# A change to a kernel

A Trainium2 kernel in raw Bass. Each change is traced through the code before it is run; then its result is given, and at the end why.

## The inputs

From the reference program:

~~~python
kernel_name = 'mk_vit_tower_cls_d2_tok_img768_r4_31c7b2'
~~~

The reference program's inputs, by name, type and shape:

~~~text
x: float32 [32, 3, 128, 128]
cls_tok: float32 [1, 1, 192]
L0_tok_a1_n1g: float32 [147]
L0_tok_a1_n1b: float32 [147]
L0_tok_a1_kqvw: float32 [147, 192]
L0_tok_a1_kqvb: float32 [192]
L0_tok_a1_projw: float32 [64, 64]
L0_tok_a1_projb: float32 [64]
L0_tok_a1_n2g: float32 [64]
L0_tok_a1_n2b: float32 [64]
L0_tok_a1_w1: float32 [64, 64]
L0_tok_a1_b1: float32 [64]
L0_tok_a1_w2: float32 [64, 64]
L0_tok_a1_b2: float32 [64]
L0_tok_a1_w: float32 [32, 64]
L0_tok_a2_n1g: float32 [576]
L0_tok_a2_n1b: float32 [576]
L0_tok_a2_kqvw: float32 [576, 192]
L0_tok_a2_kqvb: float32 [192]
L0_tok_a2_projw: float32 [64, 64]
L0_tok_a2_projb: float32 [64]
L0_tok_a2_n2g: float32 [64]
L0_tok_a2_n2b: float32 [64]
L0_tok_a2_w1: float32 [64, 64]
L0_tok_a2_b1: float32 [64]
L0_tok_a2_w2: float32 [64, 64]
L0_tok_a2_b2: float32 [64]
L0_tok_a2_w: float32 [32, 64]
L0_tok_proj_w: float32 [576, 192]
L0_tok_proj_b: float32 [192]
L0_attn_QW_w: float32 [192, 192]
L0_attn_QW_b: float32 [192]
L0_attn_KW_w: float32 [192, 192]
L0_attn_KW_b: float32 [192]
L0_attn_VW_w: float32 [192, 192]
L0_attn_VW_b: float32 [192]
L0_attn_OW_w: float32 [192, 192]
L0_attn_OW_b: float32 [192]
L0_ffn_ln1_g: float32 [192]
L0_ffn_ln1_b: float32 [192]
L0_ffn_qkv_w: float32 [576, 192]
L0_ffn_proj_w: float32 [192, 192]
L0_ffn_proj_b: float32 [192]
L0_ffn_ln2_g: float32 [192]
L0_ffn_ln2_b: float32 [192]
L0_ffn_gate_w: float32 [8, 192]
L0_ffn_gate_b: float32 [8]
L0_ffn_w1: float32 [8, 768, 192]
L0_ffn_b1: float32 [8, 768]
L0_ffn_w2: float32 [8, 192, 768]
L0_ffn_b2: float32 [8, 192]
L1_attn_A_w1: float32 [192, 384]
L1_attn_A_b1: float32 [384]
L1_attn_A_w2: float32 [384, 16]
L1_attn_A_b2: float32 [16]
L1_attn_B_w1: float32 [192, 384]
L1_attn_B_b1: float32 [384]
L1_attn_B_w2: float32 [384, 16]
L1_attn_B_b2: float32 [16]
L1_attn_C_w1: float32 [192, 384]
L1_attn_C_b1: float32 [384]
L1_attn_C_w2: float32 [384, 16]
L1_attn_C_b2: float32 [16]
L1_attn_d_w1: float32 [192, 192]
L1_attn_d_b1: float32 [192]
L1_attn_d_w2: float32 [192, 192]
L1_attn_d_b2: float32 [192]
L1_attn_D_param: float32 [192]
L1_attn_log_dt: float32 [192]
L1_ffn_Wg: float32 [8, 192]
L1_ffn_bg: float32 [8]
L1_ffn_W1: float32 [8, 469, 192]
L1_ffn_W2: float32 [8, 469, 192]
L1_ffn_W3: float32 [8, 192, 469]
~~~

## The kernel

This version passes the check below. Parts that the changes do not touch are left out, as marked.

~~~python
from contextlib import ExitStack
import concourse.bass as bass
from concourse import mybir
from concourse.alu_op_type import AluOpType as ALU
ACT = mybir.ActivationFunctionType
F32 = mybir.dt.float32
I32, U32 = mybir.dt.int32, mybir.dt.uint32
AX_X = mybir.AxisListType.X
PARTS = 128
BANK = 512
IMAGES, CHANNELS, SIDE = 32, 3, 128
EMB, FEATS = 64, 32
EPS = 1e-5
def dram(ap, offset, dims):
    return bass.AP(ap.tensor, offset, [list(d) for d in dims])
def spread(ap, axis, n):
    shape = list(ap.shape)
    return ap.unsqueeze(axis).broadcast_to(shape[:axis] + [n] + shape[axis:])
def wait(eng, sem, n):
    if not isinstance(n, int) or n > 0:
        eng.wait_ge(sem, n)
# ... lines 22 to 24 left out
    def sbuf(self, name, shape, dtype=F32):
        return self.ctx.enter_context(self.nc.sbuf_tensor(f"{self.name}_{name}", shape, dtype))
    def psum(self):
        return self.ctx.enter_context(self.nc.psum_tensor(f"{self.name}_psum", [PARTS, 8 * BANK], F32))
    def sem(self, name):
        return self.nc.alloc_semaphore(name=f"{self.name}_{name}")
# ... lines 31 to 39 left out
        self.zeros = st.sbuf("pad_zeros", [PARTS, PAD_COLS * 2])
# ... lines 41 to 77 left out
        st = Stage(nc, ctx, name)
        ps = st.psum()
        ident = st.sbuf("ident", [PARTS, PARTS])
# ... lines 81 to 91 left out
        X = [st.sbuf(f"X{p}", [PARTS, 21, 35] if first else [PARTS, 4, dim]) for p in range(2)]
# ... lines 93 to 181 left out
            def _(act):
                if first:
                    pad.inside(act, s_sent)
                    pad.edges(act)
                    pad.arrived(act)
                act.wait_ge(s_ready, 1)
                for i in range(early):
                    load(act, i, i)
            @block.gpsimd
            def _(pool):
                make_identity(nc, pool, ident, s_id)
# ... lines 193 to 251 left out
        stats = st.sbuf("stats", [PARTS, tiles, 1 if first else 2, 6])
# ... lines 253 to 274 left out
        G = st.sbuf("G", [PARTS, tiles // 2, PARTS])
# ... lines 276 to 293 left out
        def live(i):
            return 0 <= i < steps if isinstance(i, int) else True
        def schedule(eng, body):
            for t in range(6):
                body(t, t % 2)
            with eng.Fori(6, steps, 2) as t:
                body(t, 0)
                body(t + 1, 1)
            for t in range(steps, steps + 4):
                body(t, t % 2)
        block = ctx.enter_context(nc.Block())
# ... lines 305 to 326 left out
            def body(t, p):
                if live(t) and not (isinstance(t, int) and t < early):
                    load(sp, t, p)
                if isinstance(t, int) and t == 1:
                    border()
                if live(t - 4):
                    store(t - 4, p)
# ... lines 334 to 434 left out
            def finish(i, p):
                dve.wait_ge(s["m2"], i + 1)
                dve.wait_ge(s["yb"], i + 1)
                wait(dve, s["out%d" % p], twice(16 * out_dmas, i - 2, p))
                nc.vector.tensor_tensor(O[p][:].rearrange("p t e -> p (t e)"), bank(1, half), yb[:].rearrange("p t e -> p (t e)"),
                                        ALU.add).then_inc(s["fin"], 1)
# ... lines 441 to 449 left out
                    dve.sem_inc(s["gate"], 1)
# ... lines 451 to 455 left out
                    dve.sem_inc(s["gate"], 1)
# ... lines 457 to 631 left out
        st = Stage(nc, ctx, name)
        ps = st.psum()
        ident = st.sbuf("ident", [PARTS, PARTS])
# ... lines 635 to 643 left out
        X = [st.sbuf(f"X{p}", [PARTS, 21, 35]) for p in range(2)]
# ... lines 645 to 651 left out
        def copy(eng, i, p):
            eng.dma_start(dram(rows_c, i * IMG + 2 * LINE, [(SIDE, CHANNELS), (LINE, SIDE), (1, SIDE)]),
                          dram(image, i * (CHANNELS * SIDE * SIDE), [(SIDE * SIDE, CHANNELS), (SIDE, SIDE), (1, SIDE)])).then_inc(s["copied%d" % p], 16)
# ... lines 655 to 825 left out
        R = st.sbuf("R", [PARTS, tiles, SLOT])
        stats = st.sbuf("stats", [PARTS, tiles, 6])
# ... lines 828 to 847 left out
        G = st.sbuf("G", [PARTS, tiles // 2, PARTS])
# ... lines 849 to 862 left out
        def live(i):
            return 0 <= i < steps if isinstance(i, int) else True
        def schedule(eng, body, end=steps):
            for t in range(6):
                body(t, t % 2)
            with eng.Fori(6, end, 2) as t:
                body(t, 0)
                body(t + 1, 1)
            for t in range(end, steps + 4):
                body(t, t % 2)
        block = ctx.enter_context(nc.Block())
# ... lines 874 to 976 left out
            def finish(i, p):
                dve.wait_ge(s["m2"], i + 1)
                dve.wait_ge(s["yb"], i + 1)
                wait(dve, s["out%d" % p], twice(16 * OUT_DMAS, i - 2, p))
                nc.vector.tensor_tensor(O[p][:].rearrange("p t e -> p (t e)"), bank(1, half), yb[:].rearrange("p t e -> p (t e)"),
                                        ALU.add).then_inc(s["fin"], 1)
# ... lines 983 to 991 left out
                    dve.sem_inc(s["gate"], 1)
# ... lines 993 to 996 left out
                    dve.sem_inc(s["gate"], 1)
# ... lines 998 to 1157 left out
DIM, SEQ, HALF = 192, 65, 96
TOKENS = IMAGES * SEQ
TILE, NTILE = 104, 20
def project(nc, src, dst, w, b, cls):
    steps, dim, taps = IMAGES // 2, 576, 9
    ktiles = [(128 * k, 128) for k in range(4)] + [(512, 65)]
    with ExitStack() as ctx:
        st = Stage(nc, ctx, "proj")
        ps = st.psum()
        ident = st.sbuf("ident", [PARTS, PARTS])
        W = st.sbuf("W", [PARTS, 5, DIM])
        DEPTH = 4
        X = [st.sbuf(f"X{p}", [PARTS, dim + 1]) for p in range(DEPTH)]
        XT = st.sbuf("XT", [PARTS, 5, PARTS])
        O = [st.sbuf(f"O{p}", [PARTS, DIM]) for p in range(2)]
        s_w, s_id, s_ones, s_cls = st.sem("w"), st.sem("id"), st.sem("ones"), st.sem("cls")
        s_in = [st.sem(f"in{p}") for p in range(DEPTH)]
        s_out = [st.sem(f"out{p}") for p in range(2)]
        s_t, s_ts, s_t5, s_mm, s_o = st.sem("t"), st.sem("ts"), st.sem("t5"), st.sem("mm"), st.sem("o")
        block = ctx.enter_context(nc.Block())
# ... lines 1178 to 1202 left out
        def _(pool):
            make_identity(nc, pool, ident, s_id)
            for x in X:
                last = nc.gpsimd.memset(x[:, dim:], 1.0)
            last.then_inc(s_ones, 1)
# ... lines 1208 to 1229 left out
        def _(act):
            for i in range(steps):
                act.wait_ge(s_t, 5 * i + 4)
                nc.scalar.copy(XT[:, 0:4, :].rearrange("p k c -> p (k c)"), ps[:, 0:BANK]).then_inc(s_ts, 1)
        @block.vector
        def _(dve):
            for i in range(steps):
                dve.wait_ge(s_t, 5 * i + 5)
                nc.vector.tensor_copy(XT[0:EMB + 1, 4, :], ps[0:EMB + 1, BANK:BANK + PARTS]).then_inc(s_t5, 1)
                dve.wait_ge(s_mm, i + 1)
                wait(dve, s_out[i % 2], 16 * (i // 2))
                nc.vector.tensor_copy(O[i % 2][:], ps[:, (2 + i % 2) * BANK:(2 + i % 2) * BANK + DIM]).then_inc(s_o, 1)
# ... lines 1242 to 1253 left out
def attention(nc, name, src, raw, rows, known, stats, w, second):
    HG = 6
    with ExitStack() as ctx:
        st = Stage(nc, ctx, name)
        xT = st.sbuf("xT", [HALF + 1, 2, TOKENS])
        ident = st.sbuf("ident", [PARTS, PARTS])
# ... lines 1260 to 1265 left out
        with ExitStack() as ctx2:
# ... lines 1267 to 1275 left out
            COLS, NCH, WB = 416, 5, 4
# ... lines 1277 to 1394 left out
            def live(i):
                return 0 <= i < IMAGES if isinstance(i, int) else True
            def columns(i):
                return bass.ds(i * SEQ, SEQ)
# ... lines 1399 to 1497 left out
            def _(pe):
                for i in range(NTILE):
                    wait(pe, s_res, i - 7)
                    for kb in range(2):
                        last = nc.tensor.matmul(ps[0:TILE, (i % 8) * BANK:(i % 8) * BANK + DIM], oT[0:HALF + kb, kb, TILE * i:TILE * i + TILE],
                                                WT[0:HALF + kb, kb, 3, :], start=(kb == 0), stop=(kb == 1))
                    last.then_inc(s_pr, 1)
# ... lines 1505 to 1514 left out
STATE = 16
class NormedColumns:
    BANKS = 2
    PER = 4
    COPIES = 2 * (NTILE // PER)
    def __init__(self, nc, st, ps, src, rows, xT, ident, xn, affine=None, raw=None, known=None):
        self.nc, self.ps, self.src, self.rows, self.xT, self.ident, self.xn = nc, ps, src, rows, xT, ident, xn
        self.affine, self.raw, self.rounds = affine, raw, 2 if raw is not None else 1
        self.known = known
        self.stats = st.sbuf("norm_stats", [TILE, NTILE, 6]) if known is None or raw is not None else None
# ... lines 1525 to 1527 left out
        self.gb = st.sbuf("norm_gb", [HALF, 2, 2])
        self.loaded, self.gains, self.ident_done, self.consts, self.stat, self.moment, self.root, self.normed, self.in_psum, self.turned = (
            st.sem("norm_" + n) for n in ("loaded", "gains", "ident", "consts", "stat", "moment", "root", "normed", "in_psum", "turned"))
# ... lines 1531 to 1547 left out
        nc, rows, tmp = self.nc, self.rows, self.tmp
# ... lines 1549 to 1566 left out
    def turn(self, pe, then=None):
# ... lines 1568 to 1592 left out
def state_space(nc, name, rows, known, stats, gains, bandc, w):
    GROUP = 4 * SEQ
# ... lines 1595 to 1597 left out
    COLS = IMAGES * SPAN
    HCOLS = COLS // 2
    NCH = DIM // 8
    UNITS = 2 * NCH
    QUAD = 4 * SPAN
# ... lines 1603 to 1607 left out
    with ExitStack() as ctx:
        st = Stage(nc, ctx, name)
        ident = st.sbuf("ident", [PARTS, PARTS])
# ... lines 1611 to 1617 left out
        with ExitStack() as ctx2:
# ... lines 1619 to 1677 left out
            def _(pool):
# ... lines 1679 to 1682 left out
                for kb in range(2):
                    hot = EW[0:HALF, NCH // 2 * kb:NCH // 2 * (kb + 1), :].rearrange("p j (n r) -> p j n r", r=8)
                    nc.gpsimd.affine_select(out=hot, in_=hot, compare_op=ALU.not_equal, fill=-1.0, base=0,
                                            pattern=[[-8, NCH // 2], [0, STATE], [-1, 8]], channel_multiplier=1).then_inc(s_one, 1)
# ... lines 1687 to 1719 left out
            def l1(ft):
                return (PARTS * ft, PARTS) if ft < 9 else (9 * PARTS + HALF * (ft - 9), HALF)
            @block.tensor
            def _(pe):
# ... lines 1724 to 1741 left out
                for g in range(groups):
                    for ft in range(NL1):
                        c0, rows_ = l1(ft)
# ... lines 1745 to 1755 left out
            def _(act):
# ... lines 1757 to 1761 left out
                def evacuate2(g):
# ... lines 1763 to 1765 left out
                    for i, (_, slot, _) in enumerate(slots):
                        p = slice(32 * slot, 32 * slot + STATE)
                        got = ps[p, 4 * BANK:4 * BANK + GROUP].rearrange("p (i c) -> p i c", c=SEQ)
# ... lines 1769 to 1795 left out
        with ExitStack() as ctx2:
# ... lines 1797 to 1799 left out
            X = [s2.sbuf(f"X{p}", [PARTS, HCOLS]) for p in range(2)]
# ... lines 1801 to 1807 left out
            Y = [ps[:, (6 + p) * BANK:(6 + p) * BANK + QUAD] for p in range(2)]
# ... lines 1809 to 1831 left out
            def _(pool):
                pool.wait_ge(s_rep, 32)
                for n in range(UNITS):
                    _, _, cols = unit(n)
                    pool.wait_ge(s_scan, n + 1)
                    wait(pool, s_acc, n - 1)
                    nc.gpsimd.tensor_tensor(prod[n % 2][:], S[n % 2][:], crep[:, cols], ALU.mult).then_inc(s_prod, 1)
# ... lines 1839 to 1893 left out
            def _(pe):
                for i in range(NTILE):
                    wait(pe, s_res, i - 7)
                    for kb in range(2):
                        c = (i % 8) * BANK + HALF * kb
                        last = nc.tensor.transpose(ps[0:TILE, c:c + HALF], yT[:, kb, TILE * i:TILE * i + TILE], ident[0:HALF, 0:HALF])
                    last.then_inc(s_t, 1)
# ... lines 1901 to 1910 left out
EXPERTS = 8
def experts(nc, name, rows, base, h_out, known, stats, xs, ys, w, gated):
    slots = 1 if gated else 2
    ntiles = (slots * TOKENS + PARTS - 1) // PARTS + EXPERTS - 1
    ntiles += ntiles % 2
# ... lines 1916 to 1939 stand in the diff
            best = [s2.sbuf(f"best{k}", [TILE, NTILE]) for k in range(slots)]
            OH = [s2.sbuf(f"OH{k}", [TILE, NTILE, EXPERTS]) for k in range(slots)]
# ... lines 1942 to 1953 left out
            over = s2.sbuf("over", [TILE, EXPERTS, NTH])
            nt, ntin = s2.sbuf("nt", [TILE, EXPERTS]), s2.sbuf("ntin", [TILE, EXPERTS])
# ... lines 1956 to 1965 stand in the diff
            s_in = [s2.sem(f"in{p}") for p in range(2)]
            s_b, s_t, s_e, s_gate = s2.sem("b"), s2.sem("t"), s2.sem("e"), s2.sem("gate")
            whole = hidden // PARTS
# ... lines 1969 to 1992 left out
            def _(sp):
# ... lines 1994 to 1997 left out
                def body(e, p):
                    wait(sp, s_t, njobs * (e - 1))
                    sp.sem_inc(s_gate, 1)
                    for part in range(parts1):
                        frm = w["w1"][part]
                        sp.dma_start(raw1[p][:, part, 0:whole, :], dram(frm, e * (hidden * DIM), [(DIM, PARTS), (PARTS * DIM, whole), (1, DIM)])).then_inc(s_in[p], 16)
                        if left:
                            sp.dma_start(raw1[p][0:left, part, whole, :], dram(frm, e * (hidden * DIM) + whole * PARTS * DIM, [(DIM, left), (1, DIM)])).then_inc(s_in[p], 16)
                    sp.dma_start(raw2[p][:], dram(w["w2"], e * (hidden * DIM), [(hidden, HALF), (HALF * hidden, 2), (1, hidden)])).then_inc(s_in[p], 16)
                first_experts(body)
                if not gated:
# ... lines 2009 to 2025 stand in the diff
                nc.gpsimd.memset(ones[:], 1.0)
                pool.wait_ge(s_up, 1)
                nc.gpsimd.affine_select(out=upper[:], in_=upper[:], compare_op=ALU.is_gt, fill=0.0, base=0,
# ... lines 2029 to 2041 stand in the diff
                    pe.wait_ge(s_in[p], 16 * ndma * (e - p + 2) // 2 if isinstance(e, int) else (e - p) * (8 * ndma) + 16 * ndma)
                    for n, (kind, a, kb, ts) in enumerate(jobs):
# ... lines 2044 to 2049 left out
                        else:
                            c0, k = ts[0]
# ... lines 2052 to 2062 left out
                def logits(g):
# ... lines 2064 to 2068 left out
                    last.then_inc(s_lg, 1)
                norm.turn(pe, logits)
                def rank():
                    pe.wait_ge(s_oh, 1)
                    pe.wait_ge(s_up, 2)
                    pe.wait_ge(norm.turned, norm.COPIES)
                    flat = both[:].rearrange("p t e -> p (t e)")
# ... lines 2076 to 2081 stand in the diff
                def link(ins):
                    count[0] += 1
                    ins.then_inc(s_v, 1)
                    dve.wait_ge(s_v, count[0])
                dve.wait_ge(s_gt, 1)
                nc.vector.tensor_copy(GT[0:HALF, 0, :], ps[0:HALF, 0:EXPERTS])
                nc.vector.tensor_copy(GT[:, 1, :], ps[0:HALF + 1, EXPERTS:2 * EXPERTS]).then_inc(s_gts, 1)
                norm.normalise(dve)
                nc.vector.memset(chain0[:], 1.0)
                link(nc.vector.memset(start[:], 1.0))
                link(nc.vector.memset(chain0[:, :, 0:1], 0.0))
# ... lines 2093 to 2098 stand in the diff
                for k in range(slots):
                    link(nc.vector.reduce_max(best[k][:], L[:], axis=AX_X))
                    link(nc.vector.tensor_tensor(key[:], L[:], spread(best[k][:], 2, EXPERTS), ALU.is_equal))
# ... lines 2102 to 2122 left out
                link(nc.vector.tensor_tensor(place[:], spread(start[:], 1, NTILE), incl[:].rearrange("p e t -> p t e"), ALU.add))
                link(nc.vector.tensor_tensor(place[:], place[:], ps[0:TILE, BANK:BANK + NTILE * EXPERTS].rearrange("p (t e) -> p t e", e=EXPERTS), ALU.add))
# ... lines 2125 to 2136 stand in the diff
                    link(nc.vector.reciprocal(score[0][:], score[0][:]))
                    link(nc.vector.tensor_tensor(score[1][:], score[1][:], score[0][:], ALU.mult))
            @block.scalar
            def _(act):
                def body(e, p):
                    for n, (kind, a, kb, ts) in enumerate(jobs):
                        act.wait_ge(s_t, njobs * e + n + 1)
                        b = (3 + n % nbanks) * BANK
                        if kind == 1:
                            c0 = a * hidden + ts[0][0]
                            k = sum(x[1] for x in ts)
                            to = W1[0:HALF, kb, bass.ds(e, 1), c0:c0 + k].rearrange("p a c -> p (a c)")
                            nc.scalar.copy(to, ps[0:HALF, b:b + k]).then_inc(s_e, 1)
                        else:
                            k = ts[0][1]
                            to = W2[0:k, a, bass.ds(e, 1), :].rearrange("p a c -> p (a c)")
                            nc.scalar.copy(to, ps[0:k, b:b + DIM]).then_inc(s_e, 1)
                first_experts(body)
                norm.copy(act)
                other_experts(act, body)
# ... lines 2157 to 2222 stand in the diff
                        for f, (c0, k) in enumerate(fts):
# ... lines 2224 to 2355 stand in the diff
    def under(prefix, names):
        return {n: a[prefix + n] for n in names}
    xrows = scratch("xrows", [IMAGES, SIDE + 4, CHANNELS, SIDE])
    t1 = scratch("t1", [IMAGES, 33, 33, EMB])
    t2 = scratch("t2", [IMAGES, 17, 17, EMB])
# ... lines 2361 to 2368 stand in the diff
    second = {"w": {c: (a["L0_ffn_qkv_w"], DIM * i) for i, c in enumerate("qkv")}, "b": {"o": a["L0_ffn_proj_b"]},
              "lng": a["L0_ffn_ln1_g"], "lnb": a["L0_ffn_ln1_b"]}
# ... lines 2371 to 2403 left out
~~~

## The check

Each version is built for the chip and then run in the instruction-level simulator with its race detector on. The run must end, and the outputs must be finite and agree with the reference within bounds. A version can fail by a data race, a semaphore race, a deadlock, NaN or inf, wrong values, a read of memory that it has not written, or a refusal by the build. The simulator fills memory that was never written with NaN and refuses most reads of bytes that still belong to an earlier tile.

## Change 1, to the kernel above

~~~diff
--- before.py
+++ after.py
@@ -1916,24 +1916,27 @@
     hidden = 469 if gated else 768
     fts = [(c, min(PARTS, hidden - c)) for c in range(0, hidden, PARTS)]
     nft = len(fts)
-    wide = 2 * hidden if gated else hidden
-    cut = hidden if gated else hidden // 2
+    cut = hidden if gated else 384
+    direct = not gated
+    ROWS = 4096
+    XW = 2 * DIM if gated else DIM
     with ExitStack() as ctx:
         st = Stage(nc, ctx, name)
-        pos = [st.sbuf(f"pos{k}", [TILE, NTILE], U32) for k in range(slots)]
+        source = st.sbuf("source", [PARTS, ntiles], U32)
+        target = st.sbuf("target", [PARTS, ntiles], U32)
         score = [st.sbuf(f"score{k}", [TILE, NTILE]) for k in range(slots)]
         texp = st.sbuf("texp", [1, ntiles], I32)
         ident = st.sbuf("ident", [PARTS, PARTS])
-        W1 = st.sbuf("W1", [HALF + 1, 2, EXPERTS, wide])
+        W1 = st.sbuf("W1", [HALF + 1, 2, EXPERTS, 2 * cut])
         W2 = st.sbuf("W2", [PARTS, nft, EXPERTS, DIM])
         B2 = None if gated else st.sbuf("B2", [PARTS, EXPERTS, DIM])
         with ExitStack() as ctx2:
             s2 = Stage(nc, ctx2, name + "_route")
-            xT = s2.sbuf("xT", [HALF + 1, 2, TOKENS])
+            xT = s2.sbuf("xT", [TILE, 2, TOKENS])
             xn = s2.sbuf("xn", [TILE, NTILE, DIM])
             ps = s2.psum()
             norm = NormedColumns(nc, s2, ps, None, rows, xT, ident, xn, None if gated else (w["lng"], w["lnb"]), known=known)
-            zeros = s2.sbuf("zeros", [PARTS, 4 * DIM])
+            zeros = s2.sbuf("zeros", [1, XW])
             graw = s2.sbuf("graw", [EXPERTS, DIM + 1])
             GT = s2.sbuf("GT", [HALF + 1, 2, EXPERTS])
             L = s2.sbuf("L", [TILE, NTILE, EXPERTS])
@@ -1956,10 +1959,21 @@
             start = s2.sbuf("start", [TILE, EXPERTS])
             place = s2.sbuf("place", [TILE, NTILE, EXPERTS])
             pf = s2.sbuf("pf", [TILE, NTILE])
+            pos = s2.sbuf("pos", [TILE, NTILE], U32)
+            low_i, high_i = s2.sbuf("low_i", [TILE, NTILE], U32), s2.sbuf("high_i", [TILE, NTILE], U32)
+            low, high = s2.sbuf("low", [TILE, NTILE]), s2.sbuf("high", [TILE, NTILE])
+            lane_i, lane = s2.sbuf("lane_i", [TILE, PARTS], I32), s2.sbuf("lane", [TILE, PARTS])
+            tile_i, tile = s2.sbuf("tile_i", [TILE, ntiles], I32), s2.sbuf("tile", [TILE, ntiles])
+            token_i = [s2.sbuf(f"token_i{k}", [TILE, NTILE], I32) for k in range(slots)]
+            token = [s2.sbuf(f"token{k}", [TILE, NTILE]) for k in range(slots)]
+            flatT = xT[:].rearrange("p a c -> p (a c)")
+            inlane = [s2.sbuf("inlane", [TILE, NTILE, PARTS])[:], flatT[:, 0:NTILE * PARTS].rearrange("p (t l) -> p t l", l=PARTS)]
+            intile = [s2.sbuf(f"intile{k}", [TILE, NTILE, ntiles]) for k in range(slots)]
+            away = s2.sbuf("away", [PARTS, ntiles])
             tge = s2.sbuf("tge", [1, ntiles, EXPERTS])
             te = s2.sbuf("te", [1, ntiles])
-            s_g, s_fill, s_zero, s_gt, s_gts, s_lg, s_cst, s_v, s_oh, s_rank, s_pos, s_exp, s_sc, s_up = (
-                s2.sem(n) for n in ("g", "fill", "zero", "gt", "gts", "lg", "cst", "v", "oh", "rank", "pos", "exp", "sc", "up"))
+            s_g, s_keep, s_zero, s_gt, s_gts, s_lg, s_cst, s_v, s_oh, s_rank, s_slot, s_exp, s_inv, s_up = (
+                s2.sem(n) for n in ("g", "keep", "zero", "gt", "gts", "lg", "cst", "v", "oh", "rank", "slot", "exp", "inv", "up"))
             parts1 = 2 if gated else 1
             raw1 = [s2.sbuf(f"raw1{p}", [PARTS, parts1, nft, DIM]) for p in range(2)]
             raw2 = [s2.sbuf(f"raw2{p}", [HALF, 2, hidden]) for p in range(2)]
@@ -2009,17 +2023,24 @@
                     sp.dma_start(W1[HALF:HALF + 1, 1, :, :].rearrange("p e c -> p (e c)"), dram(w["b1"], 0, [(EXPERTS * hidden, 1), (1, EXPERTS * hidden)])).then_inc(s_b, 16)
                     sp.dma_start(B2[:].rearrange("p e c -> p (e c)"), dram(w["b2"], 0, [(0, PARTS), (1, EXPERTS * DIM)])).then_inc(s_b, 16)
                 sp.wait_ge(s_zero, 1)
-                for n in range(0, ntiles, 4):
-                    sp.dma_start(dram(xs, n * PARTS * DIM, [(4 * DIM, PARTS), (1, 4 * DIM)]), zeros[:]).then_inc(s_fill, 16)
+                sp.dma_start(dram(xs, 0, [(XW, 1), (1, XW)]), zeros[:]).then_inc(s_keep, 16)
+                sp.wait_ge(norm.normed, NTILE)
+                sp.dma_start(dram(xs, XW, [(XW, TILE), (TILE * XW, NTILE), (1, DIM)]), xn[:]).then_inc(s_keep, 16)
+                if gated:
+                    sp.dma_start(dram(xs, XW + DIM, [(XW, TILE), (TILE * XW, NTILE), (1, DIM)]), rows[:]).then_inc(s_keep, 16)
                 other_experts(sp, body)
                 if not gated:
                     sp.wait_ge(s_b, 32)
-                sp.wait_ge(s_fill, 16 * (ntiles // 4))
+                sp.wait_ge(s_keep, 48 if gated else 32)
             @block.gpsimd
             def _(pool):
                 norm.constants(pool)
                 nc.gpsimd.iota(order_i[:], pattern=[[-1, EXPERTS]], base=EXPERTS, channel_multiplier=0)
                 nc.gpsimd.iota(thr_i[:], pattern=[[PARTS, NTH]], base=0, channel_multiplier=0)
+                nc.gpsimd.iota(lane_i[:], pattern=[[1, PARTS]], base=0, channel_multiplier=0)
+                nc.gpsimd.iota(tile_i[:], pattern=[[1, ntiles]], base=0, channel_multiplier=0)
+                for k in range(slots):
+                    nc.gpsimd.iota(token_i[k][:], pattern=[[TILE, NTILE]], base=1 + ROWS * k, channel_multiplier=1)
                 nc.gpsimd.iota(tn_i[:], pattern=[[1, ntiles]], base=0, channel_multiplier=0).then_inc(s_cst, 1)
                 pool.wait_ge(s_cst, 1)
                 nc.gpsimd.memset(upper[:], 1.0).then_inc(s_up, 1)
@@ -2029,13 +2050,6 @@
                                         pattern=[[1, TILE]], channel_multiplier=-1).then_inc(s_up, 1)
                 nc.gpsimd.memset(zeros[:], 0.0).then_inc(s_zero, 1)
                 norm.roots(pool)
-                pool.wait_ge(s_fill, 16 * (ntiles // 4))
-                for k in range(slots):
-                    pool.wait_ge(s_pos, k + 1)
-                    for i in range(NTILE):
-                        nc.gpsimd.indirect_dma_start(out=xs, out_offset=bass.IndirectOffsetOnAxis(ap=pos[k][:, i:i + 1], axis=0),
-                                                     in_=xn[:, i, :], in_offset=None).then_inc(s_sc, 16)
-                pool.wait_ge(s_sc, 16 * NTILE * slots)
             @block.tensor
             def _(pe):
                 def body(e, p):
@@ -2076,6 +2090,12 @@
                     nc.tensor.matmul(ps[0:TILE, BANK:BANK + NTILE * EXPERTS], upper[:], flat, start=True, stop=True)
                     nc.tensor.matmul(ps[0:TILE, BANK + 256:BANK + 256 + NTILE * EXPERTS], ones[:], flat, start=True, stop=True).then_inc(s_rank, 1)
                 other_experts(pe, body, rank)
+                for k in range(slots):
+                    pe.wait_ge(s_slot, k + 1)
+                    for i in range(NTILE):
+                        last = nc.tensor.matmul(ps[:, 2 * BANK:2 * BANK + ntiles], inlane[k][:, i, :], intile[k][:, i, :],
+                                                start=(k == 0 and i == 0), stop=(k == slots - 1 and i == NTILE - 1))
+                last.then_inc(s_inv, 1)
             @block.vector
             def _(dve):
                 count = [0]
@@ -2093,6 +2113,12 @@
                 dve.wait_ge(s_cst, 1)
                 nc.vector.tensor_copy(order[:], order_i[:])
                 nc.vector.tensor_copy(thr[:], thr_i[:])
+                nc.vector.tensor_copy(lane[:], lane_i[:])
+                nc.vector.tensor_copy(tile[:], tile_i[:])
+                for k in range(slots):
+                    nc.vector.tensor_copy(token[k][:], token_i[k][:])
+                if base is not None:
+                    link(nc.vector.tensor_tensor(rows[:], rows[:], base[:], ALU.add))
                 link(nc.vector.tensor_copy(tn[:], tn_i[:]))
                 dve.wait_ge(s_lg, NTILE // norm.PER)
                 link(nc.vector.tensor_copy(L[:].rearrange("p t e -> p (t e)"), ps[0:TILE, 2 * EXPERTS:2 * EXPERTS + NTILE * EXPERTS]))
@@ -2125,12 +2151,28 @@
                 for k in range(slots):
                     link(nc.vector.tensor_tensor(key[:], place[:], OH[k][:], ALU.mult))
                     link(nc.vector.reduce_sum(pf[:], key[:], axis=AX_X))
-                    nc.vector.tensor_copy(pos[k][:], pf[:]).then_inc(s_pos, 1)
-                    dve.wait_ge(s_pos, k + 1)
+                    link(nc.vector.tensor_copy(pos[:], pf[:]))
+                    nc.vector.tensor_scalar(low_i[:], pos[:], PARTS - 1, None, ALU.bitwise_and)
+                    link(nc.vector.tensor_scalar(high_i[:], pos[:], 7, None, ALU.logical_shift_right))
+                    nc.vector.tensor_copy(low[:], low_i[:])
+                    link(nc.vector.tensor_copy(high[:], high_i[:]))
+                    link(nc.vector.tensor_tensor(intile[k][:], spread(high[:], 2, ntiles), spread(tile[:], 1, NTILE), ALU.is_equal))
+                    nc.vector.tensor_tensor(intile[k][:], intile[k][:], spread(token[k][:], 2, ntiles), ALU.mult)
+                    nc.vector.tensor_tensor(inlane[k], spread(low[:], 2, PARTS), spread(lane[:], 1, NTILE), ALU.is_equal).then_inc(s_slot, 1)
                 link(nc.vector.tensor_tensor(tge[:], spread(tn[:], 2, EXPERTS), spread(ntin[0:1, :], 1, ntiles), ALU.is_ge))
                 link(nc.vector.reduce_sum(te[:], tge[:], axis=AX_X))
                 link(nc.vector.tensor_scalar(te[:], te[:], float(EXPERTS - 1), None, ALU.min))
                 nc.vector.tensor_copy(texp[:], te[:])
+                dve.wait_ge(s_inv, 1)
+                got = ps[:, 2 * BANK:2 * BANK + ntiles]
+                if gated:
+                    nc.vector.tensor_copy(source[:], got)
+                    link(nc.vector.tensor_scalar(away[:], got, 0.0, float(ROWS), ALU.is_equal, ALU.mult))
+                    link(nc.vector.tensor_tensor(away[:], away[:], got, ALU.add))
+                    nc.vector.tensor_scalar(target[:], away[:], -1.0, None, ALU.add)
+                else:
+                    link(nc.vector.tensor_copy(target[:], got))
+                    nc.vector.tensor_scalar(source[:], target[:], ROWS - 1, None, ALU.bitwise_and)
                 if slots == 2:
                     dve.wait_ge(s_exp, 1)
                     link(nc.vector.tensor_scalar(score[0][:], score[1][:], 1.0, None, ALU.add))
@@ -2157,66 +2199,133 @@
                 if slots == 2:
                     act.wait_ge(s_rank, 1)
                     act.wait_ge(s_oh, 1)
-                    act.wait_ge(s_pos, 1)
+                    act.wait_ge(s_slot, 1)
                     nc.scalar.activation(score[1][:], score[1][:], ACT.Exp).then_inc(s_exp, 1)
         with ExitStack() as ctx2:
             s2 = Stage(nc, ctx2, name + "_tiles")
             ps = s2.psum()
-            X = [s2.sbuf(f"X{p}", [PARTS, DIM]) for p in range(2)]
-            XT = s2.sbuf("XT", [HALF + 1, 2, PARTS])
-            G = s2.sbuf("G", [PARTS, hidden])
+            RING = 4
+            X = [s2.sbuf(f"X{p}", [PARTS, XW]) for p in range(RING)]
+            XT = [s2.sbuf(f"XT{p}", [HALF + 1, 2, PARTS]) for p in range(2)]
+            GT = [s2.sbuf(f"GT{p}", [PARTS, nft, PARTS]) for p in range(2)]
+            mine = [s2.sbuf(f"mine{p}", [HALF + 1, 2, hidden]) for p in range(RING)] if direct else None
+            G = None if direct else s2.sbuf("G", [PARTS, hidden])
             act_out = s2.sbuf("act_out", [PARTS, hidden]) if gated else G
-            GT = s2.sbuf("GT", [PARTS, nft, PARTS])
             Y = [s2.sbuf(f"Y{p}", [PARTS, DIM]) for p in range(2)]
             gb = s2.sbuf("gb", [HALF, 2, 2])
-            s_in = [s2.sem(f"in{p}") for p in range(2)]
+            s_in = [s2.sem(f"in{p}") for p in range(RING)]
+            s_mine = [s2.sem(f"mine{p}") for p in range(RING)]
             s_out = [s2.sem(f"out{p}") for p in range(2)]
-            s_gb, s_xt, s_xts, s_l1, s_g1, s_g2, s_gt, s_gts, s_l2, s_y, s_gate = (
-                s2.sem(n) for n in ("gb", "xt", "xts", "l1", "g1", "g2", "gt", "gts", "l2", "y", "gate"))
+            s_gb, s_xt, s_xts, s_l1, s_g1, s_g2, s_gt, s_gts, s_l2, s_y = (
+                s2.sem(n) for n in ("gb", "xt", "xts", "l1", "g1", "g2", "gt", "gts", "l2", "y"))
             s_g = s_g2 if gated else s_g1
             gper = 1 if gated else 2
+            def turned(kb):
+                return ps[0:HALF, PARTS * kb:PARTS * kb + PARTS]
+            def across(f, n):
+                return ps[:, BANK + PARTS * f:BANK + PARTS * (f + n)]
+            def hid(c):
+                return ps[:, (3 + c) * BANK:(3 + c) * BANK + cut]
+            def hidT(p, f, n):
+                c = (1 + 2 * p) * BANK + PARTS * f
+                return ps[:, c:c + PARTS * n]
+            def made(p):
+                return ps[:, (5 + p) * BANK:(5 + p) * BANK + DIM]
             def live(i):
                 return 0 <= i < ntiles if isinstance(i, int) else True
             def schedule(eng, body):
-                for t in range(4):
-                    body(t, t % 2)
-                with eng.Fori(4, ntiles - 1, 2) as t:
-                    body(t, 0)
-                    body(t + 1, 1)
-                body(ntiles, 0)
-                body(ntiles + 1, 1)
-            def paired(each, i, p):
-                return each * (i - p + 2) // 2 if isinstance(i, int) else (i - p) * (each // 2) + each
+                for t in range(RING):
+                    body(t, t)
+                with eng.Fori(RING, ntiles - RING + 1, RING) as t:
+                    for n in range(RING):
+                        body(t + n, n)
+                for t in range(ntiles, ntiles + 2):
+                    body(t, t % RING)
+            def landed(t, n):
+                return 16 * (t // RING + 1) if isinstance(t, int) else (t - n) * (16 // RING) + 16
+            def expert(eng, i):
+                return eng.value_load(texp[0:1, i:i + 1] if isinstance(i, int) else texp[0:1, bass.ds(i, 1)], min_val=0, max_val=EXPERTS - 1)
             block = ctx2.enter_context(nc.Block())
-            @block.sync
-            def _(sp):
-                if not gated:
+            if not gated:
+                @block.sync
+                def _(sp):
                     with nc.allow_non_contiguous_dma(reason="columns of the norm's gain and bias"):
                         for n, m in enumerate(("lng", "lnb")):
                             for kb in range(2):
                                 sp.dma_start(gb[:, n, kb:kb + 1], dram(w[m], HALF * kb, [(1, HALF), (1, 1)])).then_inc(s_gb, 16)
-                def body(t, p):
-                    if live(t):
-                        wait(sp, s_xt, t - 1)
-                        sp.sem_inc(s_gate, 1)
-                        sp.dma_start(X[p][:], dram(xs, t * (PARTS * DIM), [(DIM, PARTS), (1, DIM)])).then_inc(s_in[p], 16)
-                    if live(t - 2):
-                        sp.wait_ge(s_y, t - 1)
-                        sp.sem_inc(s_gate, 1)
-                        sp.dma_start(dram(ys, (t - 2) * (PARTS * DIM), [(DIM, PARTS), (1, DIM)]), Y[p][:]).then_inc(s_out[p], 16)
-                schedule(sp, body)
+                    def body(t, n):
+                        if live(t):
+                            wait(sp, s_l1, 2 * (t - RING + 1))
+                            e = expert(sp, t)
+                            sp.dma_start(mine[n][0:HALF, :, :], W1[0:HALF, :, bass.ds(e, 1), :].rearrange("p k a c -> p k (a c)")).then_inc(s_mine[n], 16)
+                            sp.dma_start(mine[n][HALF:HALF + 1, 1, :], W1[HALF:HALF + 1, 1, bass.ds(e, 1), :].rearrange("p a c -> p (a c)")).then_inc(s_mine[n], 16)
+                    if direct:
+                        schedule(sp, body)
+            @block.gpsimd
+            def _(pool):
+                def gather(t):
+                    if t < ntiles:
+                        wait(pool, s_y if gated else s_xt, t - RING + 1)
+                        nc.gpsimd.indirect_dma_start(out=X[t % RING][:], out_offset=None, in_=dram(xs, 0, [(XW, TOKENS + 1), (1, XW)]),
+                                                     in_offset=bass.IndirectOffsetOnAxis(ap=source[:, t:t + 1], axis=0)).then_inc(s_in[t % RING], 16)
+                def scatter(t):
+                    pool.wait_ge(s_y, t + 1)
+                    if gated:
+                        nc.gpsimd.indirect_dma_start(out=h_out, out_offset=bass.IndirectOffsetOnAxis(ap=target[:, t:t + 1], axis=0),
+                                                     in_=Y[t % 2][:], in_offset=None, bounds_check=TOKENS - 1, oob_is_err=False).then_inc(s_out[t % 2], 16)
+                    else:
+                        nc.gpsimd.indirect_dma_start(out=dram(ys, 0, [(DIM, ROWS + TOKENS + 1), (1, DIM)]),
+                                                     out_offset=bass.IndirectOffsetOnAxis(ap=target[:, t:t + 1], axis=0),
+                                                     in_=Y[t % 2][:], in_offset=None).then_inc(s_out[t % 2], 16)
+                for t in range(RING - 1):
+                    gather(t)
+                for t in range(ntiles):
+                    gather(t + RING - 1)
+                    scatter(t)
                 for p in range(2):
-                    sp.wait_ge(s_out[p], 16 * ntiles // 2)
+                    pool.wait_ge(s_out[p], 16 * ntiles // 2)
             @block.tensor
             def _(pe):
-                def body(t, p):
+                def turn(t, n):
+                    pe.wait_ge(s_in[n], landed(t, n))
+                    wait(pe, s_xts, t)
+                    for kb in range(2):
+                        last = nc.tensor.transpose(turned(kb), X[n][:, HALF * kb:HALF * kb + HALF], ident[:])
+                    last.then_inc(s_xt, 1)
+                def second(k, p):
+                    e = expert(pe, k)
+                    if direct:
+                        pe.wait_ge(s_g1, 2 * k + 2)
+                    else:
+                        pe.wait_ge(s_gts, 2 * k + 2)
+                    wait(pe, s_y, k - 1)
+                    for f, (c0, w_) in enumerate(fts):
+                        last = nc.tensor.matmul(made(p), GT[p][0:w_, f, :], W2[0:w_, f, bass.ds(e, 1), :].rearrange("p a c -> p (a c)"),
+                                                start=(f == 0), stop=(f == nft - 1))
+                    last.then_inc(s_l2, 1)
+                def body_direct(t, n):
+                    p = n % 2
+                    m, k = t - 1, t - 2
+                    if live(t):
+                        turn(t, n)
+                    if live(m):
+                        q = (n - 1) % RING
+                        pe.wait_ge(s_mine[q], 2 * landed(m, q))
+                        pe.wait_ge(s_xts, m + 1)
+                        wait(pe, s_g1, 2 * (m - 1))
+                        for f in range(nft):
+                            for kb in range(2):
+                                last = nc.tensor.matmul(hidT(1 - p, f, 1), mine[q][0:HALF + kb, kb, PARTS * f:PARTS * f + PARTS],
+                                                        XT[1 - p][0:HALF + kb, kb, :], start=(kb == 0), stop=(kb == 1))
+                            if f in (3, nft - 1):
+                                last.then_inc(s_l1, 1)
+                    if live(k):
+                        second(k, p)
+                def body_turned(t, n):
+                    p = n % 2
                     m = t - 1
                     if live(t):
-                        pe.wait_ge(s_in[p], paired(16, t, p))
-                        wait(pe, s_xts, t)
-                        for kb in range(2):
-                            last = nc.tensor.transpose(ps[0:HALF, PARTS * kb:PARTS * kb + PARTS], X[p][:, HALF * kb:HALF * kb + HALF], ident[:])
-                        last.then_inc(s_xt, 1)
+                        turn(t, n)
                     if live(m):
                         pe.wait_ge(s_g, gper * t)
                         wait(pe, s_gts, 2 * m)
@@ -2224,132 +2333,123 @@
                             last = nc.tensor.transpose(ps[0:k, BANK + PARTS * f:BANK + PARTS * f + PARTS], G[:, c0:c0 + k], ident[:])
                         last.then_inc(s_gt, 1)
                     if live(t):
-                        e = pe.value_load(texp[0:1, t:t + 1] if isinstance(t, int) else texp[0:1, bass.ds(t, 1)], min_val=0, max_val=EXPERTS - 1)
+                        e = expert(pe, t)
                         pe.wait_ge(s_xts, t + 1)
-                        wait(pe, s_g1, 2 // (1 if not gated else 2) * t)
+                        wait(pe, s_g1, t if gated else 2 * t)
                         if gated:
                             wait(pe, s_g2, t)
                         for c in range(2):
                             for kb in range(2):
                                 k = HALF if kb == 0 or gated else HALF + 1
-                                last = nc.tensor.matmul(ps[:, (3 + c) * BANK:(3 + c) * BANK + cut], XT[0:k, kb, :],
-                                                        W1[0:k, kb, bass.ds(e, 1), cut * c:cut * c + cut].rearrange("p a c -> p (a c)"),
+                                last = nc.tensor.matmul(hid(c), XT[p][0:k, kb, :], W1[0:k, kb, bass.ds(e, 1), cut * c:cut * c + cut].rearrange("p a c -> p (a c)"),
                                                         start=(kb == 0), stop=(kb == 1))
                             last.then_inc(s_l1, 1)
                     if live(m):
-                        e = pe.value_load(texp[0:1, m:m + 1] if isinstance(m, int) else texp[0:1, bass.ds(m, 1)], min_val=0, max_val=EXPERTS - 1)
-                        pe.wait_ge(s_gts, 2 * t)
-                        wait(pe, s_y, m)
-                        out = ps[:, 5 * BANK:5 * BANK + DIM]
-                        for f, (c0, k) in enumerate(fts):
-                            last = nc.tensor.matmul(out, GT[0:k, f, :], W2[0:k, f, bass.ds(e, 1), :].rearrange("p a c -> p (a c)"),
-                                                    start=(f == 0), stop=(f == nft - 1))
-                        last.then_inc(s_l2, 1)
-                schedule(pe, body)
+                        second(m, 1 - p)
+                schedule(pe, body_direct if direct else body_turned)
             @block.scalar
             def _(act):
                 if not gated:
                     act.wait_ge(s_gb, 64)
-                def body(t, p):
+                def body_direct(t, n):
+                    p = n % 2
                     m = t - 1
                     if live(m):
+                        wait(act, s_l2, m - 1)
+                        for c, (f, w_) in enumerate(((0, 4), (4, nft - 4))):
+                            act.wait_ge(s_l1, 2 * m + c + 1)
+                            nc.scalar.activation(GT[1 - p][:, f:f + w_, :].rearrange("p f c -> p (f c)"), hidT(1 - p, f, w_), ACT.Gelu).then_inc(s_g1, 1)
+                def body_turned(t, n):
+                    p = n % 2
+                    m = t - 1
+                    if live(m) and nft > 4:
                         act.wait_ge(s_gt, t)
-                        wait(act, s_l2, m)
-                        if nft > 4:
-                            nc.scalar.copy(GT[:, 4:, :].rearrange("p f c -> p (f c)"), ps[:, 2 * BANK:2 * BANK + PARTS * (nft - 4)]).then_inc(s_gts, 1)
+                        wait(act, s_l2, m - 1)
+                        nc.scalar.copy(GT[1 - p][:, 4:, :].rearrange("p f c -> p (f c)"), across(4, nft - 4)).then_inc(s_gts, 1)
                     if live(t):
-                        for c in range(2 if not gated else 1):
+                        for c in range(1 if gated else 2):
                             act.wait_ge(s_l1, 2 * t + c + 1)
                             if c == 0:
-                                wait(act, s_gt if not gated else s_g2, t)
-                            nc.scalar.activation(act_out[:, cut * c:cut * c + cut], ps[:, (3 + c) * BANK:(3 + c) * BANK + cut],
-                                                 ACT.Silu if gated else ACT.Gelu).then_inc(s_g1, 1)
-                schedule(act, body)
+                                wait(act, s_g2 if gated else s_gt, t)
+                            nc.scalar.activation(act_out[:, cut * c:cut * c + cut], hid(c), ACT.Silu if gated else ACT.Gelu).then_inc(s_g1, 1)
+                schedule(act, body_direct if direct else body_turned)
             @block.vector
             def _(dve):
                 if not gated:
-                    nc.vector.memset(XT[HALF:HALF + 1, :, :], 1.0)
+                    for p in range(2):
+                        nc.vector.memset(XT[p][HALF:HALF + 1, :, :], 1.0)
                     dve.wait_ge(s_gb, 64)
-                def body(t, p):
-                    m, n = t - 1, t - 2
-                    if live(n) and not gated:
-                        e = dve.value_load(texp[0:1, n:n + 1] if isinstance(n, int) else texp[0:1, bass.ds(n, 1)], min_val=0, max_val=EXPERTS - 1)
+                def columns(t, p):
+                    dve.wait_ge(s_xt, t + 1)
+                    wait(dve, s_l1, 2 * (t - 1))
+                    for kb in range(2):
+                        if gated:
+                            last = nc.vector.tensor_copy(XT[p][0:HALF, kb, :], turned(kb))
+                        else:
+                            last = nc.vector.tensor_scalar(XT[p][0:HALF, kb, :], turned(kb), gb[:, 0, kb:kb + 1], gb[:, 1, kb:kb + 1], ALU.mult, ALU.add)
+                    last.then_inc(s_xts, 1)
+                def finish(k, n):
+                    p = n % 2
+                    if not gated:
+                        e = expert(dve, k)
+                    dve.wait_ge(s_l2, k + 1)
+                    if not isinstance(k, int) or k >= 2:
+                        dve.wait_ge(s_out[p], 16 * (k // 2) if isinstance(k, int) else (k - p) * 8)
+                    if gated:
+                        nc.vector.tensor_tensor(Y[p][:], made(p), X[n][:, DIM:2 * DIM], ALU.add).then_inc(s_y, 1)
+                    else:
+                        nc.vector.tensor_tensor(Y[p][:], made(p), B2[:, bass.ds(e, 1), :].rearrange("p a c -> p (a c)"), ALU.add).then_inc(s_y, 1)
+                def body(t, n):
+                    p = n % 2
+                    m, k = t - 1, t - 2
                     if live(t):
-                        dve.wait_ge(s_xt, t + 1)
-                        wait(dve, s_l1, 2 * t)
-                        for kb in range(2):
-                            got = ps[0:HALF, PARTS * kb:PARTS * kb + PARTS]
-                            if gated:
-                                last = nc.vector.tensor_copy(XT[0:HALF, kb, :], got)
-                            else:
-                                last = nc.vector.tensor_scalar(XT[0:HALF, kb, :], got, gb[:, 0, kb:kb + 1], gb[:, 1, kb:kb + 1], ALU.mult, ALU.add)
-                        last.then_inc(s_xts, 1)
-                    if live(m):
+                        columns(t, p)
+                    if live(m) and not direct:
                         dve.wait_ge(s_gt, t)
-                        wait(dve, s_l2, m)
+                        wait(dve, s_l2, m - 1)
                         if gated:
-                            nc.vector.tensor_copy(GT[:, 0:3, :].rearrange("p f c -> p (f c)"), ps[:, BANK:BANK + 3 * PARTS]).then_inc(s_gts, 1)
-                            k = fts[3][1]
-                            nc.vector.tensor_copy(GT[0:k, 3, :], ps[0:k, BANK + 3 * PARTS:BANK + 4 * PARTS]).then_inc(s_gts, 1)
+                            nc.vector.tensor_copy(GT[1 - p][:, 0:3, :].rearrange("p f c -> p (f c)"), across(0, 3)).then_inc(s_gts, 1)
+                            w_ = fts[3][1]
+                            nc.vector.tensor_copy(GT[1 - p][0:w_, 3, :], ps[0:w_, BANK + 3 * PARTS:BANK + 4 * PARTS]).then_inc(s_gts, 1)
                         else:
-                            nc.vector.tensor_copy(GT[:, 0:4, :].rearrange("p f c -> p (f c)"), ps[:, BANK:BANK + 4 * PARTS]).then_inc(s_gts, 1)
-                    if live(n):
-                        dve.wait_ge(s_l2, n + 1)
-                        if not isinstance(n, int) or n >= 2:
-                            dve.wait_ge(s_out[p], paired(16, n - 2, p))
-                        y = ps[:, 5 * BANK:5 * BANK + DIM]
-                        if gated:
-                            nc.vector.tensor_copy(Y[p][:], y).then_inc(s_y, 1)
-                        else:
-                            nc.vector.tensor_tensor(Y[p][:], y, B2[:, bass.ds(e, 1), :].rearrange("p a c -> p (a c)"), ALU.add).then_inc(s_y, 1)
+                            nc.vector.tensor_copy(GT[1 - p][:, 0:4, :].rearrange("p f c -> p (f c)"), across(0, 4)).then_inc(s_gts, 1)
+                    if live(k):
+                        finish(k, (n - 2) % RING)
                     if live(t) and gated:
                         dve.wait_ge(s_l1, 2 * t + 2)
                         dve.wait_ge(s_g1, t + 1)
                         wait(dve, s_gt, t)
-                        nc.vector.tensor_tensor(G[:], act_out[:], ps[:, 4 * BANK:4 * BANK + cut], ALU.mult).then_inc(s_g2, 1)
+                        nc.vector.tensor_tensor(G[:], act_out[:], hid(1), ALU.mult).then_inc(s_g2, 1)
                 schedule(dve, body)
+        if gated:
+            return
         with ExitStack() as ctx2:
             s2 = Stage(nc, ctx2, name + "_sum")
             Yg = [s2.sbuf(f"Y{k}", [TILE, NTILE, DIM]) for k in range(slots)]
-            s_ga = [[s2.sem(f"ga{k}{i}") for i in range(5)] for k in range(slots)]
-            s_v, s_base, s_out = s2.sem("v"), s2.sem("base"), s2.sem("out")
-            per = NTILE // 5
+            PIECES = 5
+            per = NTILE // PIECES
+            s_ga = [[s2.sem(f"ga{k}{i}") for i in range(PIECES)] for k in range(slots)]
+            s_v = s2.sem("v")
             block = ctx2.enter_context(nc.Block())
             @block.sync
             def _(sp):
-                if h_out is not None:
-                    for q in range(5):
-                        sp.wait_ge(s_v, slots * per * (q + 1))
-                        sp.dma_start(dram(h_out, q * per * TILE * DIM, [(DIM, TILE), (TILE * DIM, per), (1, DIM)]), rows[:, per * q:per * q + per, :]).then_inc(s_out, 16)
-                    sp.wait_ge(s_out, 80)
-            @block.gpsimd
-            def _(pool):
-                for i in range(NTILE):
+                for q in range(PIECES):
                     for k in range(slots):
-                        nc.gpsimd.indirect_dma_start(out=Yg[k][:, i, :], out_offset=None, in_=dram(ys, 0, [(DIM, ntiles * PARTS), (1, DIM)]),
-                                                     in_offset=bass.IndirectOffsetOnAxis(ap=pos[k][:, i:i + 1], axis=0)).then_inc(s_ga[k][i // per], 16)
+                        sp.dma_start(Yg[k][:, per * q:per * q + per, :],
+                                     dram(ys, (ROWS * k + 1 + TILE * per * q) * DIM, [(DIM, TILE), (TILE * DIM, per), (1, DIM)])).then_inc(s_ga[k][q], 16)
             @block.vector
             def _(dve):
-                if base is not None:
-                    for i in range(NTILE):
-                        nc.vector.tensor_tensor(rows[:, i, :], rows[:, i, :], base[:, i, :], ALU.add).then_inc(s_base, 1)
-                    dve.wait_ge(s_base, NTILE)
                 n = 0
-                for q in range(5):
+                for q in range(PIECES):
                     for k in range(slots):
-                        dve.wait_ge(s_ga[k][q], 16 * per)
+                        dve.wait_ge(s_ga[k][q], 16)
                         wait(dve, s_v, n)
                         for i in range(per * q, per * q + per):
-                            if slots == 1:
-                                ins = nc.vector.tensor_tensor(rows[:, i, :], rows[:, i, :], Yg[k][:, i, :], ALU.add)
-                            else:
-                                ins = nc.vector.scalar_tensor_tensor(rows[:, i, :], Yg[k][:, i, :], score[k][:, i:i + 1], rows[:, i, :], ALU.mult, ALU.add)
-                            ins.then_inc(s_v, 1)
+                            nc.vector.scalar_tensor_tensor(rows[:, i, :], Yg[k][:, i, :], score[k][:, i:i + 1], rows[:, i, :], ALU.mult, ALU.add).then_inc(s_v, 1)
                             n += 1
-                    if stats is not None:
-                        dve.wait_ge(s_v, n)
-                        for i in range(per * q, per * q + per):
-                            nc.vector.bn_stats(stats[:, i, :], rows[:, i, :])
+                    dve.wait_ge(s_v, n)
+                    for i in range(per * q, per * q + per):
+                        nc.vector.bn_stats(stats[:, i, :], rows[:, i, :])
 def tower(nc, a, out):
     def scratch(name, shape):
         return nc.dram_tensor(name, shape, F32, kind="Internal").ap()
@@ -2361,8 +2461,8 @@
     h0 = scratch("h0", [TOKENS, DIM])
     gains = scratch("gains", [DIM, IMAGES * (SEQ + 1)])
     bandc = scratch("bandc", [2 * STATE, IMAGES * (SEQ + 1)])
-    xs = scratch("xs", [5120, DIM])
-    ys = scratch("ys", [5120, DIM])
+    xs = scratch("xs", [TOKENS + 1, 2 * DIM])
+    ys = scratch("ys", [8192, DIM])
     performer_names = ("n1g", "n1b", "kqvw", "kqvb", "projw", "projb", "n2g", "n2b", "w1", "b1", "w2", "b2", "w")
     ssm_names = [m + s for m in "ABCd" for s in ("_w1", "_b1", "_w2", "_b2")] + ["D_param", "log_dt"]
     first = {"w": {c: (a["L0_attn_" + c.upper() + "W_w"], 0) for c in "qkvo"}, "b": {c: a["L0_attn_" + c.upper() + "W_b"] for c in "qkvo"}}
~~~

### Trace

1. Hunks in order.
- Sizes: `cut` is 469 or 384. `source`/`target` replace the kept `pos`. W1 keeps its width (938 or 768). xT grows to TILE partitions, and zeros becomes one row.
- Route buffers: lane, tile, token, low/high, `inlane`, `intile`, `away`; semaphores s_keep, s_slot, s_inv.
- SP route: a zero row, xn and (gated) rows go to xs.
- Pool route: new iotas, and the scatter is removed.
- PE route: inverse-permutation matmuls into bank 2.
- DVE route: copies, the base add, one-hots, source/target.
- Tile stage: X ring of 4, double XT/GT, `mine`, indirect gather and scatter, new PSUM map.
- Sum stage: plain loads, non-gated only. xs and ys are resized.

2. Schedule. Gated: (2080+127)//128 = 17, +7 = 24 tiles. Other: 33+7 = 40. Both divide by RING. `Fori(4, ntiles-3, 4)` runs 4..20 or 4..36, covering tiles up to 23 or 39; tails are ntiles and ntiles+1. Tail indices t-1 and t-2 reach the last tile, so each tile runs once.

3. Does the inverse cover each slot? token = 1 + p + 104i + 4096k. `intile` is (pos>>7 == tile)*token and `inlane` is (pos&127 == lane). The matmul gives out[lane, tile] over 104 partitions, summed over 20 or 40 matmuls in one group, width 24 or 40 in bank 2. Positions are unique, so a slot holds a token or 0. The largest value, 6176, is exact in fp32. All 128 lanes are written, and source/target are fully written before the block ends.

4. Is `inlane[1]`, which lies over xT, free? It needs 2560 of 4160 columns on 104 partitions, hence the new xT height. xT's last printed use is the logits; DVE has waited `s_lg` at NTILE//PER before. On PE, `s_slot` 1 and 2 gate each k. The intile product precedes the inlane compare on the in-order DVE, and completion of the latter carries s_slot. In k=1, low and pos are rewritten after k=0's DVE reads, and PE does not read them. No conflict.

5. Bank 2 in route: the expert jobs start at bank 3 and rank uses bank 1. `rank` waited for norm.turned at COPIES, so norm banks are drained. DVE reads bank 2 after s_inv. The chain PE, s_inv, DVE, s_exp forms no cycle, since ACT needs s_rank, s_oh and s_slot 1 but not s_inv, and the job work precedes the new PE loop.

6. Operands: `bitwise_and` with 127 and the shift by 7 are on uint32, integer in and out. Raw-bit mode takes the immediate as raw bits; how the builder encodes a Python int is not printed. away+got has one PSUM input, which is legal. Gated target: token-1, or 4095 for pads, above TOKENS-1 = 2079, so dropped. Other target: ys rows up to 6176 < 8192; source is target & 4095, giving 1+p+104i or 0.

7. xs: row 0 is zeros and rows 1..2080 are xn; in gated the second half-row is rows. s_keep is 3*16 = 48 or 32, matching the DMA count. SP reads xn after norm.normed = NTILE; the increments are left out, but the name and its count fit one per tile. The gather reads TOKENS+1 rows, all written.

8. Does the base add race with SP's copy of rows? `rows[:] += base` runs on DVE after normalise, while SP's rows DMA waits only for normed. With gated and a base, nothing orders them. The caller is left out. Gated has no affine norm and feeds h_out, whereas the two-slot stage has lng/lnb and bn_stats. A base is the outer residual of the nested L0_ffn block, which has its own norms, so it fits the non-gated call. There SP does not read rows. The suspicion stays as a remaining risk.

9. Gather ring. gather(t) waits `t-RING+1`. For t=4, s_xt ≥ 1 means tile 0 is transposed; gated s_y ≥ 1 means finish(0) has read X[0]. landed(8,0) = 48; in the loop at t=8, (8-0)*4+16 = 48. For m=t-1 with n=0, q=3: (7-3)*4+16 = 32 = 16*(7//4+1). Correct.

10. mine: two DMAs of 16 per tile; PE waits 2*landed, 32 for tile 0. SP reloads tile 4 after s_l1 ≥ 2, which is both increments of tile 0, and PE had waited the full count before. Only the full sum is used. Rows 0..95 and row 96 of kb=1 are loaded, exactly what `HALF + kb` reads. XT row 96 is memset in both buffers, and DVE order plus s_xts covers it.

11. Direct PSUM: turned in bank 0; hidT parity 0 in banks 1,2, parity 1 in 3,4; made in 5,6. L1 of m waits s_g1 ≥ 2(m-1), so Gelu of m-2 is complete. ACT's first Gelu reads f 0..3 after the f==3 increment while PE moves to the second bank. GT write of m waits s_l2 ≥ m-1, so second(m-2) is done. second(k) waits s_g1 2k+2 and s_y ≥ k-1. XT of t waits s_l1 ≥ 2(t-1), so L1 of t-2 is done. Shapes: lhsT [97,128], rhs [97,128], hidden on partitions, matching W2.

12. Gated: G transposes of m go to bank 1 after s_gts ≥ 2m; hid banks 3,4 are rewritten after s_g1 and s_g2 ≥ t; G is rewritten after s_gt ≥ t. nft is 4, the last 85 rows, copied by DVE as `w_`. ACT has no GT part, and s_gts gains two per tile. finish reads X[(n-2)%4], still held.

13. Deadlock? Pool does gather(t+3), then scatter(t), which needs finish(t) in DVE body t+2, needing only tiles up to t+2. gather(t+3) needs s_y ≥ t, met by scatter(t-1)'s wait. Progress holds. Y reuse: k=2 waits s_out[0] ≥ 16, k=4 waits 32; loop form 8*(k-p) gives 32.

14. Concurrent scatters. In ys, pad slots of several tiles all write row 0, and scatters t and t+1 may be in flight together. Row 0 is never read, so values are safe. A detector following actual rows could object. The removed code issued unordered scatters to distinct rows, so it does not close this. Gated pads are dropped.

15. Sum stage: loads rows 4096k+1+416q.., each written by a scatter in the finished block, since Pool waits both s_out at 16*ntiles/2. Scores are as before. bn_stats follows a wait on all s_v.

16. Space, non-gated route: growth about 10240+6400+1024+320+320+400+160, less 2304, near 16 KiB. Persistent weights are 93 KB, and left-out buffers keep the total from being formed. It is tight, and aliasing the second inlane saves 10 KiB.

17. Weighing: nothing printed fails for certain. The riskiest accesses are the row-0 scatters, the rows DMA if gated has a base, and space. The ring reuses close with `wait(pool, s_y if gated else s_xt, t - RING + 1)`. The forecast is a pass, with a race as the main alternative.

Verdict before the run: it passes the check (chance of passing: 70 in 100).

### Result

The version failed with a data race.

~~~text
RaceCondition: Single-core race (core 0)
WRITE(ys) without proper synchronization with prior op WRITE(ys) that updates moe_tiles_out0 to 48, but this WRITE only waited on moe_tiles_out0 >= 32 since its last clear or decrement (88 increments before that are not counted). Both are SDMA packets (numbered per (queue, engine) ring, over the whole run, in the order their producers registered them): prior is packets on SWDGE queue 0 (qPoolDynamic) engines 11,12,13,14,15 (#12 on engine 0); current is packets on SWDGE queue 0 (qPoolDynamic) engines 9,10,11,12,13,14,15 (#14 on engine 0): the two DMAs spray these bytes over their engines differ [cut]
Prior Instruction I-8556 :  PL DMACopy out=[dt.float32@ys_set:[[192, 6177], [1, 192]]] in=[dt.float32@moe_tiles_Y0_set:[[192, 128], [1, 192]], dt.uint32@moe_target_set+4:[[40, 128], [1, 1]], R[Pool_last_index_8554]] queue=qPoolDynamic mode=Copy oob_is_err=True cce_op=AluOpType.bypass single_packet=False ant_dge_precooked=False  update:S[moe_tiles_out0]+=16
Current Instruction I-8564 :  PL DMACopy out=[dt.float32@ys_set:[[192, 6177], [1, 192]]] in=[dt.float32@moe_tiles_Y1_set:[[192, 128], [1, 192]], dt.uint32@moe_target_set+5:[[40, 128], [1, 1]], R[Pool_last_index_8562]] queue=qPoolDynamic mode=Copy oob_is_err=True cce_op=AluOpType.bypass single_packet=False ant_dge_precooked=False  update:S[moe_tiles_out1]+=16
~~~

## Trying a fix

Step 14 found it. I-8556 (`target` column 4, `moe_tiles_out0` to 48) and I-8564 (column 5) both put pad slots in `ys` row 0, with only `moe_tiles_out0` >= 32 waited for. Pads need an index that the bounds check drops; serialising scatters would keep repeated indices inside one DMA.

~~~diff
--- before.py
+++ after.py
@@ -2172,5 +2172,7 @@
                     nc.vector.tensor_scalar(target[:], away[:], -1.0, None, ALU.add)
                 else:
-                    link(nc.vector.tensor_copy(target[:], got))
+                    link(nc.vector.tensor_scalar(away[:], got, 0.0, float(2 * ROWS), ALU.is_equal, ALU.mult))
+                    link(nc.vector.tensor_tensor(away[:], away[:], got, ALU.add))
+                    link(nc.vector.tensor_copy(target[:], away[:]))
                     nc.vector.tensor_scalar(source[:], target[:], ROWS - 1, None, ALU.bitwise_and)
                 if slots == 2:
@@ -2277,5 +2279,5 @@
                         nc.gpsimd.indirect_dma_start(out=dram(ys, 0, [(DIM, ROWS + TOKENS + 1), (1, DIM)]),
                                                      out_offset=bass.IndirectOffsetOnAxis(ap=target[:, t:t + 1], axis=0),
-                                                     in_=Y[t % 2][:], in_offset=None).then_inc(s_out[t % 2], 16)
+                                                     in_=Y[t % 2][:], in_offset=None, bounds_check=ROWS + TOKENS, oob_is_err=False).then_inc(s_out[t % 2], 16)
                 for t in range(RING - 1):
                     gather(t)
~~~

A pad gets 8192, above the bound 6176, so it writes nothing, while `8192 & 4095` still gathers row 0 of `xs`. Tokens keep their distinct rows, so no two scatters share bytes. The new instructions reuse the allocated `away` and take one PSUM input each, as the gated branch does. The remaining risk is a fault further on that this race hid, in the gated call or the sum stage. Chance of passing: 82 in 100.

The patched version passed the check.

The run confirms that dropping the pad rows removes the race; the patched version was not run on a chip. The patch cures the fault: pad slots now write nothing, in one scatter or across two, and no wait between scatters is added, so they can still overlap. It gives up no part of the change, at the price of two more DVE instructions, each followed by the wait that `link` adds on DVE. The gated branch already drops its pads, and the passing run shows no other place that fails the check.

## Why change 1 failed

The Trainium skill's page "DMA: Bandwidth & Descriptors" decides the case: sharing a queue does not order the writes of two DMAs, a wait on the first one's completion semaphore does. Before the change the shared row did not exist: `ys` was written by plain DMAs in disjoint blocks of `PARTS * DIM` elements, and the removed scatters into `xs` had distinct rows.

On a chip the results would not be harmed by this pair: the sum stage starts at row `ROWS * k + 1`, so row 0 is never read. Only the checker objects.

The trace in hindsight. Step 14 had the fault, then reasoned "Row 0 is never read, so values are safe". It did add that "A detector following actual rows could object", and step 17 listed the scatters among the risks. The forecast still let harmless values outweigh the check's own rule, under which unordered writes to the same memory fail. Step 13 counted the waits on `s_out` for the reuse of `Y` only; asking which of them stands between two neighbouring scatters would have shown that none does.

Step 8 guessed at a caller that is left out, from the shape of the arguments. It did not establish whether a gated call has a base. Step 16 added up the growth of the route stage and the persistent weights only. It omitted the tile stage, where `mine` alone takes 4 * 2 * 768 * 4 = 24576 bytes per partition. The patched version keeps the base and SP lines of step 8 and all these buffers, and its pass shows neither a race there in the simulator nor a lack of space.

To carry over. When a scatter is inverted so that padding slots share a dummy row, drop those slots by the bounds check, give each a spare row of its own, or find the completion wait between every two scatters that can hit that row. Such a wait still leaves repeated indices inside one scatter. A row nobody reads makes the values safe but does not order the writes for a race detector.
